# A change to a kernel

A Trainium2 kernel in raw Bass. Each change is traced through the code before it is run; then its result is given, and at the end why.

## The inputs

From the reference program:

~~~python
kernel_name = 'mk_seq_postln_d2_jaxref_r8_b3aab1'
~~~

The reference program's inputs, by name, type and shape:

~~~text
L0_attn_x: float32 [16, 256, 128]
L0_attn_W_state: float32 [128, 128]
L0_attn_b_state: float32 [128]
L0_attn_W_gate: float32 [128, 128]
L0_attn_b_gate: float32 [128]
L0_ffn_gate_w: float32 [8, 128]
L0_ffn_shared_gate: float32 [256, 128]
L0_ffn_shared_up: float32 [256, 128]
L0_ffn_shared_down: float32 [128, 256]
L0_ffn_r_gate: float32 [8, 256, 128]
L0_ffn_r_up: float32 [8, 256, 128]
L0_ffn_r_down: float32 [8, 128, 256]
L1_attn_Wq_w: float32 [128, 128]
L1_attn_Wq_b: float32 [128]
L1_attn_Wk_w: float32 [128, 128]
L1_attn_Wk_b: float32 [128]
L1_attn_Wv_w: float32 [128, 128]
L1_attn_Wv_b: float32 [128]
L1_attn_Wo_w: float32 [128, 128]
L1_attn_Wo_b: float32 [128]
L1_attn_Ww_w: float32 [16, 128]
L1_attn_Ww_b: float32 [16]
L1_attn_Wr_w: float32 [16, 128]
L1_attn_Wr_b: float32 [16]
L1_ffn_Wqkv: float32 [6, 128, 3072]
L1_ffn_q_scale: float32 [6, 64]
L1_ffn_k_scale: float32 [6, 64]
L1_ffn_Wo: float32 [6, 1024, 128]
L1_ffn_ln_g: float32 [6, 128]
L1_ffn_ln_b: float32 [6, 128]
L1_ffn_W1: float32 [6, 128, 682]
L1_ffn_b1: float32 [6, 682]
L1_ffn_W2: float32 [6, 341, 128]
L1_ffn_b2: float32 [6, 128]
~~~

## The kernel

This version passes the check below. Parts that the changes do not touch are left out, as marked.

~~~python
from contextlib import ExitStack
import numpy as np
import concourse.bass as bass
from concourse import mybir
F32 = mybir.dt.float32
F32R = mybir.dt.float32r
I32 = mybir.dt.int32
ALU = mybir.AluOpType
ACT = mybir.ActivationFunctionType
X_AX = mybir.AxisListType.X
P = 128
NB, NT, C = 16, 256, 128
NC, W = 8, 32
N = NB * W
DEPTH, HEADS, DH = 6, 16, 64
INNER = HEADS * DH
DI = 341
FB = [128, 128, 85]
E = 8
MAGIC = 1597463007.0
RANK = {"x": -4, "a": -3, "n": -2.5, "b": -2, "c": -1, "p": -0.5, "e": 0.5, "w": 1, "f": 5, "f1": 1, "f2": 2, "soon": 0.15}
class Tok:
    __slots__ = ("q", "at", "t")
    def __init__(self, q, at, t):
        self.q, self.at, self.t = q, at, t
class Queue:
    def __init__(self, sem):
        self.sem, self.ops, self.clock = sem, [], 0.0
    def __call__(self, fn, cost, *after):
        start = max([self.clock] + [t.t + (0.13 if t.q is self else 0.2) for t in flat(after)])
        self.clock = start + cost
        tok = Tok(self, len(self.ops), self.clock)
        self.ops.append((fn, after))
        return tok
class Dmas:
    def __init__(self, sem):
        self.sem, self.n = sem, 0
def flat(after):
    for t in after:
        if isinstance(t, (list, tuple)):
            yield from flat(t)
        elif t is not None:
            yield t
def count_up(queues):
    named = {q: set() for q in queues}
    for q in queues:
        for _, after in q.ops:
            for t in flat(after):
                if t.q in named:
                    named[t.q].add(t.at)
    value = {}
    for q in queues:
        for n, at in enumerate(sorted(named[q])):
            value[(q, at)] = n + 1
    return value
def play(q, eng, value):
    seen = {}
    for i, (fn, after) in enumerate(q.ops):
        need = {}
        for t in flat(after):
            v = value[(t.q, t.at)] if isinstance(t.q, Queue) else t.at
            need[t.q] = max(v, need.get(t.q, 0))
        for src, v in need.items():
            if seen.get(src, 0) < v:
# ... lines 65 to 67 left out
        if (q, i) in value:
            ins.then_inc(q.sem, 1)
def take_turns(lanes, known):
    ahead = {}
    lanes = list(lanes)
    for g in list(lanes):
        ahead[g] = next(g, None)
    while True:
        best = None
        for g in lanes:
            if ahead[g] is None:
                continue
            rank, q, needs = ahead[g]
            t = q.clock
            for n in needs:
                if isinstance(n, Ring):
                    n = n.soonest()
                elif isinstance(n, tuple):
                    n = known.get(n, False)
                if n is False:
                    t = None
                    break
                for x in flat([n]):
                    t = max(t, x.t + (0.13 if x.q is q else 0.2))
            if t is not None and (best is None or (t, rank) < best[:2]):
                best = (t, rank, g)
        if best is None:
            assert all(ahead[g] is None for g in lanes), [ahead[g] for g in lanes]
            return
        soon = best[0] + RANK["soon"]
        for g in lanes:
            if ahead[g] is None or g is best[2]:
                continue
            rank, q, needs = ahead[g]
            if rank >= best[1]:
                continue
            t = q.clock
            for n in needs:
                if isinstance(n, Ring):
                    n = n.soonest()
                elif isinstance(n, tuple):
                    n = known.get(n, False)
                if n is False:
                    t = None
                    break
                for x in flat([n]):
                    t = max(t, x.t + (0.13 if x.q is q else 0.2))
            if t is not None and t <= soon:
                best = (t, rank, g)
        ahead[best[2]] = next(best[2], None)
class Ring:
    def __init__(self, bank, banks):
        self.bank, self.free_now, self.readers = bank, list(banks), {b: [] for b in banks}
    def when(self, b):
        return max([t.t for t in flat(self.readers[b])], default=0.0)
    def soonest(self):
        if not self.free_now:
            return False
        return self.readers[min(self.free_now, key=self.when)]
    def take(self):
        b = min(self.free_now, key=self.when)
        self.free_now.remove(b)
        return b, self.bank[b], self.readers[b]
    def free(self, b, *readers):
        self.readers[b] = list(readers)
        self.free_now.append(b)
def columns(sizes):
    at, out = 0, {}
    for name, n in sizes:
        out[name] = slice(at, at + n)
        at += n
    return out, at
KC, KC_N = columns([("ident", 128), ("center", 128), ("heads", 16), ("mean", 1), ("rank", 8), ("mask", 3 * 64)])
WA, WA_N = columns([("ws", 128), ("wg", 128), ("router", 8), ("sg", 256), ("su", 256), ("sd", 256),
                    ("eg", E * 256), ("eu", E * 256), ("ed", E * 256)])
WB, WB_N = columns([("wq", 128), ("wk", 128), ("ww", 128), ("wr", 128), ("wv", 8 * 128), ("wo", 128), ("perm", 8 * 128)])
BA, BA_N = columns([("bs", 1), ("bg", 1), ("bq", 1), ("bk", 1), ("bw", 1), ("br", 1), ("bv", 8), ("bo", 1)])
def program(nc, x_d, kc_d, wa_d, wb_d, ba_d, tab_d, qs_d, wqkv_d, wo_d, w1_d, w2_d, vec_d, out_d, keep_d):
    with ExitStack() as ctx:
        def sb(name, shape, dt=F32):
            return ctx.enter_context(nc.sbuf_tensor(name, shape, dt))
        def sem(name):
            return ctx.enter_context(nc.semaphore(name))
        bank = [ctx.enter_context(nc.psum_tensor(f"bank{i}", [P, 512], F32)) for i in range(8)]
        pe, dv, ac, po = (Queue(sem(n)) for n in ("s_pe", "s_dv", "s_ac", "s_po"))
        sp = Queue(sem("s_sp"))
        def size(ap):
            n = 1
            for d in ap.shape[1:]:
                n *= d
            return n
        def dma(group, out, in_, *after):
            group.n += 16
            k = sp(lambda e: e.dma_start(out, in_).then_inc(group.sem, 16) and None, 0.65, *after)
            return Tok(group, group.n, k.t + 2.0)
        def mm(out, l, r, *after, st=True, sp_=True):
            n, m = size(r), size(l)
            cost = 0.048 if m <= 64 else max(0.107, n * 2 * 2 / 2400)
            return pe(lambda e: e.matmul(out, l, r, start=st, stop=sp_), cost, *after)
        def mm3(out, l, r, *after):
            for n, (a, b) in enumerate(((0, 0), (1, 0), (0, 1))):
                k = pe(lambda e, a=a, b=b, n=n: e.matmul(out, l[a], r[b], start=n == 0, stop=n == 2), size(r[b]) / 2400, *after)
            return k
        def tr(out, in_, *after):
            return pe(lambda e: e.transpose(out, in_, kc[:, KC["ident"]]), 0.107, *after)
        def act(out, in_, f, *after, scale=1.0, bias=0.0):
            return ac(lambda e: e.activation(out, in_, f, scale=scale, bias=bias), 0.06 + size(out) / 1200, *after)
        def tt(q, out, a, b, op, *after):
            n = size(out)
            return q(lambda e: e.tensor_tensor(out, a, b, op), 0.066 + n / 960 if q is dv else 0.1 + 0.00175 * n if n > 512 else 0.1 + 0.0021 * n, *after)
        def stt(out, a, s, b, op0, op1, *after):
            return dv(lambda e: e.scalar_tensor_tensor(out, a, s, b, op0, op1), 0.1 + size(out) / 960, *after)
        def ts(out, a, s1, s2, op0, op1, *after):
            cost = 0.066 + size(out) / 960
            if op1 is None:
                return dv(lambda e: e.tensor_scalar(out, a, s1, None, op0), cost, *after)
            return dv(lambda e: e.tensor_scalar(out, a, s1, s2, op0, op1), cost, *after)
        def red(out, in_, op, *after):
            return dv(lambda e: e.tensor_reduce(out, in_, axis=X_AX, op=op), 0.066 + size(in_) / 960, *after)
        kc = sb("kc", [P, KC_N])
# ... lines 188 to 192 left out
        wqkv = sb("wqkv", [P, 2, 3 * INNER], F32R)
# ... lines 194 to 198 left out
        tab = sb("tab", [P, 2, 4, DH])
        qsb = sb("qsb", [P, 2, 4, DH])
        halo = sb("halo", [P, 2, NB])
        zero = sb("zero", [P, NB])
        xs = sb("xs", [P, 2, 2, N], F32R)
        sq = sb("sq", [P, 2, 512])
        m1 = sb("m1", [P, 4, 512])
        m2 = sb("m2", [P, 2, 512])
        ss = sb("ss", [P, 2, 32])
        nw = sb("nw", [P, 2, 3, 32])
        qT = sb("qT", [P, 2, 8, P])
        S = sb("S", [P, 2, 1024])
        On = sb("On", [P, 1, 1024])
        OT = sb("OT", [P, 2, 8, P])
        vst = sb("vst", [P, 2, 512])
        P2 = sb("P2", [P, 8, P])
        mx = sb("mx", [P, 2, 2, 16])
# ... lines 216 to 231 left out
        g_tab = [Dmas(sem(f"d_tab{i}")) for i in range(2)]
# ... lines 233 to 246 left out
        def rsqrt(rank, a, y, t, *after):
            n = size(a) / 960 + 0.066
            k = dv(lambda e: e.tensor_scalar(t.bitcast(I32), a.bitcast(I32), 1, None, ALU.logical_shift_right), n, *after)
            yield rank, dv, [k]
            k = dv(lambda e: e.tensor_scalar(y.bitcast(I32), t.bitcast(I32), -1.0, MAGIC, ALU.mult, ALU.add), n, k)
            for _ in range(3):
                yield rank, dv, [k]
                k = tt(dv, t, y, y, ALU.mult, k)
                yield rank, dv, [k]
                k = stt(t, t, -0.5, a, ALU.mult, ALU.mult, k)
                yield rank, dv, [k]
                k = stt(y, t, 1.5, y, ALU.add, ALU.mult, k)
            return k
        LN = [(lc[:, :], ls[:, :]), (gg[:, 0, :], gg[:, 1, :]), (hh[:, 0, :], hh[:, 1, :])]
        def layernorm(rank, ring, b, src, src_ready, last, busy):
            bc, bs = LN[b]
            yield rank, pe, [ring, src_ready]
            i, pb, free = ring.take()
            k = mm(pb[:, :], kc[:, KC["center"]], src, free, src_ready, t_kc)
            yield rank, ac, [k, busy]
            a1 = act(bc, pb[:, :], ACT.Copy, k, busy)
            a2 = act(bs, pb[:, :], ACT.Square, k, busy)
            ring.free(i, a1, a2)
            yield rank, pe, [ring, a2]
            i, pb, free = ring.take()
            for j in range(4):
                k = mm(pb[:, j:j + 1], bs[:, 128 * j:128 * j + 128], kc[:, KC["mean"]], a2, free)
            yield rank, dv, [k]
            k = ts(lv[:, b, :], pb[:, 0:4], 1e-5, None, ALU.add, None, k)
            ring.free(i, k)
            yield rank, dv, [k]
            k = yield from rsqrt(rank, lv[:, b, :], lr[:, b, 0, :], lr[:, b, 1, :], k)
            yield rank, pe, [ring, k]
            i, pb, free = ring.take()
            for j in range(4):
                k2 = mm(pb[:, 128 * j:128 * j + 128], lr[:, b, 0, j:j + 1].to_broadcast([P, P]), ident, k, free)
            yield rank, dv, [k2, a1]
            k = last(bc, pb[:, :], [k2, a1])
            ring.free(i, k)
            return k
        ringA = Ring(bank, range(8))
        V = lambda i: big0[:, 1024 + 512 * i:1536 + 512 * i]
# ... lines 289 to 305 left out
        t_zero = dv(lambda e: e.memset(zero[:, :], 0.0), 0.1)
        st = {}
        def K(when, *key):
            return key if when else None
# ... lines 310 to 342 left out
        def first_norm():
            for c in range(NC):
                yield c, dv, [("hist", c)]
                k1 = stt(rA, tg, 1.0, hist[c % 2], ALU.add, ALU.mult, st["hist", c], st["kg", c], st.get(("x1", c - 1)))
                st["u0", c] = k1
                yield c, dv, [k1]
                k2 = stt(rA, rA, 0.5, xin[c % 2], ALU.mult, ALU.add, k1)
                st["u1", c] = k2
                yield c, dv, [K(c >= 2, "x1_read", c - 2)]
                last = lambda xc, rstd, w: tt(dv, x1[c % 2], xc, rstd, ALU.mult, w, st.get(("x1_read", c - 2)))
                st["x1", c] = yield from layernorm(c, ringA, 0, rA, k2, last, st.get(("x1", c - 1)))
# ... lines 354 to 402 left out
        def gated(rank, h, was, g, u):
            (ig, pg, kg), (iu, pu, ku) = g, u
            yield rank, ac, [kg, was]
            ka = act(h, pg[:, :], ACT.Tanh, kg, was, scale=0.5)
            yield rank, dv, [ka]
            k = stt(h, h, 1.0, pg[:, :], ALU.add, ALU.mult, ka, kg)
            ringA.free(ig, k)
            yield rank, dv, [k, ku]
            k = stt(h, h, 0.5, pu[:, :], ALU.mult, ALU.mult, k, ku)
            ringA.free(iu, k)
            return k
        def shared():
            for c in range(NC):
                for f in range(2):
                    got = []
                    for w in ("sg", "su"):
                        yield c, pe, [ringA, ("x1", c)]
                        i, pb, free = ringA.take()
                        w0 = WA[w].start + 128 * f
                        got.append((i, pb, mm(pb[:, :], wa[:, w0:w0 + 128], x1[c % 2], free, st["x1", c])))
                    yield c, ac, [K(c, "hs_read", c - 1)]
                    st["hs", c, f] = yield from gated(c, hs[f], st.get(("hs_read", c - 1)), *got)
# ... lines 425 to 476 left out
        def fast_weights():
            for c in range(NC):
# ... lines 479 to 482 left out
                def project(w, f, out, scale, bias, extra=None):
                    yield c, pe, [ringA, ready]
                    i, pb, free = ringA.take()
                    k = mm(pb[:, :], wb[w], x, free, ready)
                    yield c, ac, [k, done]
                    k1 = act(out, pb[:, :], f, k, done, half, scale=scale, bias=bias)
                    k2 = act(extra, pb[:, :], ACT.Square, k, done, scale=1.0, bias=bias) if extra is not None else None
                    ringA.free(i, k1, k2)
                    return k1, k2
# ... lines 492 to 511 left out
                out = []
                for n, (s, w, d) in enumerate(((q_s, kq, qn), (k_s, kk, kw))):
                    yield c, pe, [ringA, k]
                    i, pb, free = ringA.take()
                    for j in range(4):
                        a = 128 * (4 * n + j)
                        k2 = mm(pb[:, 128 * j:128 * j + 128], wide[:, a:a + 128], ident, k, free)
                    st["wide_read"] = k2
                    yield c, dv, [k2]
                    out.append(tt(dv, d, s, pb[:, :], ALU.mult, k2, w, done))
                    ringA.free(i, out[-1])
                yield c, dv, [out[1], kw_]
                kn = stt(kw, tw, 1.0, kw, ALU.add, ALU.mult, kw_, out[1])
                yield c, pe, [ringA]
                ia, acc, acc_free = ringA.take()
                ahead = None
                for r in range(9):
                    nxt = None
                    if r < 8:
                        yield c, pe, [ringA]
                        i, pb, free = ringA.take()
                        v0 = 128 * r
                        k = mm(pb[:, :], wb["wv"][:, v0:v0 + 128], x, free, ready)
                        pr = m1[:, r % 2, :]
                        yield c, dv, [k]
                        b1 = BA["bv"].start + r
                        k = stt(pr, pb[:, :], ba[:, b1:b1 + 1], kw, ALU.add, ALU.mult, k, kn)
                        ringA.free(i, k)
                        yield c, dv, [k]
                        k = red(Ar[:, r % 2, :], pr.rearrange("p (s t) -> p t s", s=NB), ALU.add, k, st.get(("Ar", r % 2)))
                        z = zr[r % 2]
                        yield c, po, [k]
# ... lines 544 to 547 left out
                    if ahead is not None:
                        r0, z0_, k0 = ahead
                        yield c, pe, [k0]
                        p0 = 128 * r0
                        ka = mm(acc[:, :], wb["perm"][:, p0:p0 + 128], z0_, k0, acc_free, st=(r0 == 0), sp_=(r0 == 7))
                        st["zr", r0 % 2] = ka
                    ahead = nxt
                yield c, dv, [ka, kr_]
                k = stt(tq, tq, 1.0, acc[:, :], ALU.add, ALU.mult, ka, kr_)
                ringA.free(ia, k)
                yield c, pe, [ringA, k]
                i, pb, free = ringA.take()
                k = mm(pb[:, :], wb["wo"], tq, free, k)
                st["fw_done"] = k
# ... lines 562 to 566 left out
                k = st["x", c] = yield from layernorm(c, ringA, 2, rC, k, last, st.get(("x", c - 1)))
                dma(g_keep, keep_d[:, c, :], Xr[:, c, :], k)
        take_turns([recurrence(), first_norm(), router(), shared(), experts(), fast_weights()], st)
        print("ESTA", [round(q.clock) for q in (pe, dv, ac, po, sp)])
        phase = [Tok(q, len(q.ops) - 1, q.clock) for q in (pe, dv, ac, po)]
        t_keep = Tok(g_keep, g_keep.n, sp.clock + 2.0)
        kT = big0[:, :].rearrange("p (r b s t) -> p r b s t", r=8, b=NB, s=2)
        V2 = big1[:, :].rearrange("p (b n) -> p b n", b=NB)
        z0 = po(lambda e: e.memset(big0[:, :], 0.0), 7.0, phase)
        z1 = po(lambda e: e.memset(big1[:, :], 0.0), 7.0, phase)
        rg = Ring(bank, [0, 1, 2, 3])
        for b in rg.readers:
            rg.readers[b] = phase
        L = {}
        units = [(l, c) for l in range(DEPTH) for c in range(NC)]
        tiles = [(u, i) for u in range(len(units)) for i in range(4)]
        NG, NU = len(tiles), len(units)
        t_vec = dma(g_vec, vec[:, :, :], vec_d)
        for c in range(NC):
            L["X", -1, c] = st["x", c]
        def load_rest(l):
            L["wo", l] = dma(g_wo, wo[:, :, :], wo_d[l], L.get(("wo_read", l - 1)), phase)
        def load_ffn(l):
            w = [L.get(("ffn_read", l - 1)), phase]
            dma(g_ffn, w1[:, :], w1_d[l], w)
            L["ffn", l] = dma(g_ffn, w2[:, :, :], w2_d[l], w)
        def shifted(rank, dst, c, kind, *after):
            v = Xr[:, c, :].rearrange("p (b t) -> p b t", b=NB)
            d = dst.rearrange("p (b t) -> p b t", b=NB)
            edge = zero if c == 0 else halo[:, kind, :]
            yield rank, ac, list(flat(after))
            a = [act(dst[0:64, :], Xr[0:64, c, :], ACT.Copy, *after)]
            yield rank, ac, []
            a.append(act(d[64:128, :, 1:W], v[64:128, :, 0:W - 1], ACT.Copy, *after))
            yield rank, ac, []
            a.append(act(d[64:128, :, 0], edge[64:128, :], ACT.Copy, *after, L.get(("halo", kind)), t_zero))
            yield rank, ac, [a[-1]]
            L["halo", kind] = act(halo[64:128, kind, :], v[64:128, :, W - 1], ACT.Copy, *after, a[-1])
            return a + [L["halo", kind]]
        def lane_x():
            for u, (l, c) in enumerate(units):
                rank = 4 * u + RANK["x"]
                hi, lo = xs[:, u % 2, 0, :], xs[:, u % 2, 1, :]
                wide = lambda ap: ap.rearrange("p (b t) -> p b t", b=NB)
                v = wide(Xr[:, c, :])
                edge = zero if c == 0 else halo[:, 0, :]
                after = [L.get(("xs_read", u - 2)), L.get(("X", l - 1, c)), phase, L.get(("halo", 0)), t_zero]
                parts = [(hi[0:64, :], lo[0:64, :], Xr[0:64, c, :]),
                         (wide(hi)[64:128, :, 1:W], wide(lo)[64:128, :, 1:W], v[64:128, :, 0:W - 1]),
                         (wide(hi)[64:128, :, 0], wide(lo)[64:128, :, 0], edge[64:128, :])]
                ks = []
                for h, d, src in parts:
                    yield rank, ac, [("X", l - 1, c), K(u >= 2, "xs_read", u - 2)]
                    after[1] = L["X", l - 1, c]
                    k = act(h, src, ACT.Copy, after)
                    yield rank, dv, [k]
                    ks += [k, tt(dv, d, src, h, ALU.subtract, k, after)]
                yield rank, ac, [ks[-1]]
                L["halo", 0] = act(halo[64:128, 0, :], v[64:128, :, W - 1], ACT.Copy, ks)
                L["xs", u] = ks + [L["halo", 0]]
        def lane_weights():
            n6 = 0
            for l in range(DEPTH):
                rank = 4 * NC * l - 3.5
                for n in range(6):
                    cols, raw = slice(512 * n, 512 * n + 512), stage[:, n6 % 2, :]
                    yield rank, sp, [L.get(("stage", n6 % 2))]
                    k = dma(g_big[n6 % 2], raw, wqkv_d[l, :, cols], L.get(("stage", n6 % 2)), phase)
                    yield rank, ac, [k, K(l, "qkv_read", l - 1, n)]
                    k1 = act(wqkv[:, 0, cols], raw, ACT.Copy, k, L.get(("qkv_read", l - 1, n)), phase)
                    yield rank, dv, [k1]
                    k2 = tt(dv, wqkv[:, 1, cols], raw, wqkv[:, 0, cols], ALU.subtract, k, k1, L.get(("qkv_read", l - 1, n)), phase)
                    L["stage", n6 % 2] = [k1, k2]
                    L["wqkv", l, n] = [k1, k2]
                    n6 += 1
        def lane_tables():
            kq = None
            for u, (l, c) in enumerate(units):
                rank = 4 * u - 4
                if c == 0:
                    yield rank, sp, []
                    kq = dma(g_qs[l % 2], qsb[:, l % 2, :, :], qs_d[l], L.get(("tab", u - 1)), phase)
                yield rank, sp, [K(u >= 2, "tab_read", u - 2)]
                k = dma(g_tab[u % 2], tab[:, u % 2, :, :], tab_d[c], L.get(("tab_read", u - 2)), phase)
                yield rank, po, [k, kq]
                L["tab", u] = tt(po, tab[:, u % 2, :, :], tab[:, u % 2, :, :], qsb[:, l % 2, :, :], ALU.mult, k, kq)
        def lane_a():
            for g, (u, i) in enumerate(tiles):
                l, c = units[u]
                rank = g + RANK["a"]
                if g == 0:
                    load_rest(0)
                    load_ffn(0)
                xt = [xs[:, u % 2, n, 128 * i:128 * i + 128] for n in range(2)]
                prods = []
                for part in range(4):
                    isk, h8 = part // 2, part % 2
                    yield rank, pe, [rg, ("xs", u), ("wqkv", l, part)]
                    ib, pb, free = rg.take()
                    k = mm3(pb[:, :], xt, [wqkv[:, n, 512 * part:512 * part + 512] for n in range(2)], free, L["xs", u],
                            L["wqkv", l, part])
                    if i == 3 and c == NC - 1:
                        L["qkv_read", l, part] = k
                    s3 = part % 2
                    yield rank, ac, [k, K(4 * g + part >= 2, "sq", 4 * g + part - 2)]
                    ks = act(sq[:, s3, :], pb[:, :], ACT.Square, k, L.get(("sq", 4 * g + part - 2)))
                    ct, sn = tab[:, u % 2, 2 * isk, :], tab[:, u % 2, 2 * isk + 1, :]
                    o1 = m1[:, part, :].rearrange("p (h d) -> p h d", d=DH)
                    o2 = m2[:, s3, :].rearrange("p (h d) -> p h d", d=DH)
                    pv = pb[:, :].rearrange("p (h d) -> p h d", d=DH)
                    yield rank, dv, [ks, ("tab", u), K(g, "m1", g - 1, part)]
                    k1 = tt(dv, o1, pv, ct.unsqueeze(1).to_broadcast([P, 8, DH]), ALU.mult, k, ks, L["tab", u],
                            L.get(("m1", g - 1, part)))
                    yield rank, dv, [L.get(("m2", s3))]
                    k2 = tt(dv, o2[:, :, 0:32], pv[:, :, 32:64], sn[:, 0:32].unsqueeze(1).to_broadcast([P, 8, 32]), ALU.mult,
                            L.get(("m2", s3)))
                    k2 = tt(dv, o2[:, :, 32:64], pv[:, :, 0:32], sn[:, 32:64].unsqueeze(1).to_broadcast([P, 8, 32]), ALU.mult)
                    rg.free(ib, ks, k2)
                    yield rank, dv, [K(g, "rot", g - 1)]
                    kr = red(ss[:, g % 2, 8 * part:8 * part + 8], sq[:, s3, :].rearrange("p (h d) -> p h d", d=DH), ALU.add, ks,
                             L.get(("ss", g % 2)))
                    L["sq", 4 * g + part] = kr
                    yield rank, po, [k2]
                    ka = tt(po, m1[:, part, :], m1[:, part, :], m2[:, s3, :], ALU.add, k1, k2)
                    L["m2", s3] = ka
                    prods.append(ka)
                L["prods", g] = (kr, prods)
                if i == 3:
                    L["tab_read", u] = k2
                for par in range(2):
                    yield rank, pe, [rg, ("wqkv", l, 4 + par)]
                    ib, pb, free = rg.take()
                    col = 2 * INNER + 512 * par
                    k = mm3(pb[:, :], xt, [wqkv[:, n, col:col + 512] for n in range(2)], free, L["wqkv", l, 4 + par])
                    if i == 3 and c == NC - 1:
                        L["qkv_read", l, 4 + par] = k
                    yield rank, ac, [k, K(g, "v", g - 1)]
                    kv = act(vst[:, par, :], pb[:, :], ACT.Copy, k, L.get(("v", g - 1)))
                    rg.free(ib, kv)
                    rows = 64 * par + 32 * (c % 2)
                    yield rank, sp, [kv, K(g >= 4, "av", g - 4)]
                    for b in range(4):
                        kd = dma(g_v[g % 4], V2[rows:rows + 32, 4 * i + b, :], vst[32 * b:32 * b + 32, par, :], kv, z1,
                                 L.get(("av", g - 4)))
                L["v", g] = kd
                if i == 3:
                    L["xs_read", u] = k
        def lane_n():
            for g in range(NG):
                rank = g + RANK["n"]
                yield rank, dv, [("prods", g), K(g >= 2, "rot", g - 2)]
                kr, prods = L["prods", g]
                nm, y, t = (nw[:, g % 2, n, 0:32] for n in range(3))
                k = ts(nm, ss[:, g % 2, :], 1e-24, None, ALU.max, None, kr, L.get(("nw", g % 2)))
                L["ss", g % 2] = k
                yield rank, dv, [k]
                k = yield from rsqrt(rank, nm, y, t, k)
                ready = []
                for part, ka in enumerate(prods):
                    o1 = m1[:, part, :].rearrange("p (h d) -> p h d", d=DH)
                    rb = y[:, 8 * part:8 * part + 8].unsqueeze(2).to_broadcast([P, 8, DH])
                    yield rank, po, [k, ka]
                    ready.append(tt(po, o1, o1, rb, ALU.mult, k, ka))
                    L["rot", g, part] = ready[-1]
                L["nw", g % 2] = ready[-1]
                L["rot", g] = ready
        def lane_b():
            for g, (u, i) in enumerate(tiles):
                l, c = units[u]
                rank = g + RANK["b"]
                done = []
                for part in range(4):
                    isk, h8 = part // 2, part % 2
                    yield rank, pe, [rg, ("rot", g, part)]
                    ib, pb, free = rg.take()
                    for j in range(4):
                        k = tr(pb[:, 128 * j:128 * j + 128], m1[:, part, 128 * j:128 * j + 128], free, L["rot", g, part])
                    L["m1", g, part] = k
                    if isk:
                        d = kT[:, 4 * h8:4 * h8 + 4, 4 * i:4 * i + 4, c % 2, :]
                        yield rank, ac, [k, z0, K(g >= 4, "sim", g - 4)]
                        for j in range(4):
                            a = act(d[:, j], pb[:, 128 * j:128 * j + 128].rearrange("p (b t) -> p b t", b=4), ACT.Copy, k, z0,
                                    L.get(("sim", g - 4)))
                    else:
                        yield rank, ac, [k, K(g >= 2, "sim", g - 2)]
                        a = act(qT[:, g % 2, 4 * h8:4 * h8 + 4, :], pb[:, :].rearrange("p (r t) -> p r t", r=4), ACT.Copy, k,
                                L.get(("sim", g - 2)))
                    rg.free(ib, a)
                    done.append(a)
                L["T", g] = done
        def lane_c():
            for g, (u, i) in enumerate(tiles):
                l, c = units[u]
                rank = g + RANK["c"]
                msk = kc[:, KC["mask"]].rearrange("p (v k) -> p v k", v=3)[:, 0 if c == 0 else 1 + c % 2, :]
                s = g % 2
                Sv = S[:, s, :].rearrange("p (r q k) -> p q r k", q=2, r=8)
                S16 = S[:, s, :].rearrange("p (h k) -> p h k", h=16)
                yield rank, pe, [("T", g), K(g, "masked", g - 1)]
                for r in range(8):
                    for par in range(2):
                        rows = slice(64 * par, 64 * par + 64)
                        for b in range(4):
                            k = mm(bank[4 + par][32 * b:32 * b + 32, 64 * r:64 * r + 64], qT[rows, s, r, 32 * b:32 * b + 32],
                                   kT[rows, r, 4 * i + b, :, :].rearrange("p s t -> p (s t)"), L["T", g],
                                   L.get(("masked", g - 1)), z0)
                L["sim", g] = k
                ka = []
                for par in range(2):
                    pv = bank[4 + par][:, :].rearrange("p (r k) -> p r k", r=8)
                    yield rank, dv, [k, K(g >= 2, "S", g - 2)]
                    ka.append(tt(dv, Sv[:, par], pv, msk.unsqueeze(1).to_broadcast([P, 8, 64]), ALU.add, k,
                                 L.get(("S", g - 2)), phase))
                L["masked", g] = ka
                yield rank, dv, ka
                k = red(mx[:, s, 0, :], S16, ALU.max, ka)
                yield rank, po, [k]
                k = tt(po, S16, S16, mx[:, s, 0, :].unsqueeze(2).to_broadcast([P, 16, 64]), ALU.subtract, k)
                yield rank, ac, [k]
                kx = act(S[:, s, :], S[:, s, :], ACT.Exp, k)
                L["exp", g] = kx
                yield rank, dv, [kx]
                k = red(mx[:, s, 1, :], S16, ALU.add, kx)
                L["summed", g] = k
                yield rank, dv, [k]
                L["sum", g] = dv(lambda e, s=s: e.reciprocal(rs[:, s, 0, :], mx[:, s, 1, :]), 0.2, k, L.get(("On", g - 2)))
        def lane_p():
            for g in range(NG):
                rank = g + RANK["p"]
                ko = []
                for h in range(2):
                    yield rank, pe, [rg, ("exp", g)]
                    ib, pb, free = rg.take()
                    for j in range(4):
                        r = 4 * h + j
                        k = tr(pb[:, 128 * j:128 * j + 128], S[:, g % 2, 128 * r:128 * r + 128], free, L["exp", g])
                    yield rank, ac, [k, K(g, "av", g - 1)]
                    ko.append(act(P2[:, 4 * h:4 * h + 4, :], pb[:, :].rearrange("p (r t) -> p r t", r=4), ACT.Copy, k,
                                  L.get(("av", g - 1))))
                    rg.free(ib, ko[-1])
                yield rank, dv, [("summed", g)]
                L["S", g] = [k, L["summed", g]]
                L["P2", g] = ko
        def lane_d():
            for g, (u, i) in enumerate(tiles):
                s = g % 2
                ko = []
                yield g, pe, [("P2", g), ("v", g), K(g, "On", g - 1)]
                for r in range(8):
                    for par in range(2):
                        rows = slice(64 * par, 64 * par + 64)
                        for b in range(4):
                            k = mm(bank[6 + par][32 * b:32 * b + 32, 64 * r:64 * r + 64], P2[rows, r, 32 * b:32 * b + 32],
                                   V2[rows, 4 * i + b, 64 * r:64 * r + 64], L["P2", g], L["v", g], L.get(("On", g - 1)), z1)
                L["av", g] = k
                for par in range(2):
                    yield g, dv, [k, ("sum", g), K(g, "OnT", g - 1)]
                    o = On[:, 0, :].rearrange("p (r q d) -> p r q d", q=2, d=DH)[:, :, par, :]
                    rb = rs[:, s, 0, :].rearrange("p (r q) -> p q r", q=2)[:, par].unsqueeze(2).to_broadcast([P, 8, DH])
                    ko.append(tt(dv, o, bank[6 + par][:, :].rearrange("p (r d) -> p r d", d=DH), rb, ALU.mult, k, L["sum", g],
                                 L.get(("OnT", g - 1))))
                L["On", g] = ko
        def lane_e():
            for g in range(NG):
                ko = []
                rank = g + RANK["e"]
                for h8 in range(2):
                    yield rank, pe, [rg, ("On", g)]
                    ib, pb, free = rg.take()
                    for j in range(4):
                        r = 4 * h8 + j
                        k = tr(pb[:, 128 * j:128 * j + 128], On[:, 0, 128 * r:128 * r + 128], free, L["On", g])
                    yield rank, ac, [k, K(g >= 2, "OT_read", g - 2)]
                    a = act(OT[:, g % 2, 4 * h8:4 * h8 + 4, :], pb[:, :].rearrange("p (r t) -> p r t", r=4), ACT.Copy, k,
                            L.get(("OT_read", g - 2)))
                    rg.free(ib, a)
                    ko.append(a)
                L["OnT", g] = k
                L["OT", g] = ko
        def lane_w():
            for g, (u, i) in enumerate(tiles):
                l, c = units[u]
                rank = g + RANK["w"]
                yield rank, pe, [rg, ("OT", g), ("wo", l)]
                ib, pb, free = rg.take()
                for r in range(8):
                    k = mm(pb[:, 0:128], wo[:, r, :], OT[:, g % 2, r, :], free, L["OT", g], L["wo", l], st=(r == 0),
                           sp_=(r == 7))
                L["OT_read", g] = k
                L["wo_read", l] = k
                if i == 3 and c == NC - 1 and l + 1 < DEPTH:
                    load_rest(l + 1)
                xv = Xr[:, c, 128 * i:128 * i + 128]
                yield rank, dv, [k]
                k = tt(dv, xv, pb[:, 0:128], xv, ALU.add, k, L["xs", u], L["X", l - 1, c])
                rg.free(ib, k)
                L["res", g] = k
        def lane_f():
            for u, (l, c) in enumerate(units):
                rank = 4 * u + RANK["f"]
                v = lambda n, rows=P, l=l: vec[0:rows, l, n:n + 1]
                yield rank, ac, [("res", 4 * u + i) for i in range(4)]
                ready = [L["res", 4 * u + i] for i in range(4)]
                a = yield from shifted(rank, x2s[:, :], c, 1, ready, L.get("x2s_read"))
                def last(xc, rstd, w):
                    return tt(dv, xn[:, :], xc, rstd, ALU.mult, w, L.get("xn_read"))
                k = yield from layernorm(rank, rg, 0, x2s[:, :], a, last, L.get("ln"))
                L["x2s_read"] = L["ln"] = k
                yield rank, ac, [k]
                kn = act(xn[:, :], xn[:, :], ACT.Identity, k, t_vec, scale=v(7), bias=v(8))
                kgs = []
                for f, rows in enumerate(FB):
                    yield rank + RANK["f1"], pe, [rg, kn, ("ffn", l)]
                    ig, pg, free = rg.take()
                    kg = mm(pg[0:rows, :], w1[:, DI + 128 * f:DI + 128 * f + rows], xn[:, :], free, kn, L["ffn", l])
                    yield rank + RANK["f1"], ac, [kg]
                    kgs.append(act(gg[0:rows, f, :], pg[0:rows, :], ACT.Gelu, kg, L.get(("gg", f)), bias=v(3 + f, rows)))
                    rg.free(ig, kgs[-1])
                kh = []
                for f, rows in enumerate(FB):
                    yield rank + RANK["f1"], pe, [rg]
                    ia, pa, free = rg.take()
                    ka = mm(pa[0:rows, :], w1[:, 128 * f:128 * f + rows], xn[:, :], free)
                    yield rank + RANK["f1"], dv, [ka, kgs[f], L.get("hh_read")]
                    k = stt(hh[0:rows, f, :], pa[0:rows, :], v(f, rows), gg[0:rows, f, :], ALU.add, ALU.mult, ka, kgs[f],
                            L.get("hh_read"))
                    L["gg", f] = k
                    rg.free(ia, k)
                    kh.append(k)
                L["xn_read"] = ka
                yield rank + RANK["f2"], pe, [rg, *kh]
                ib, pb, free = rg.take()
                for f, rows in enumerate(FB):
                    k = mm(pb[:, :], w2[0:rows, f, :], hh[0:rows, f, :], free, kh, st=(f == 0), sp_=(f == 2))
                L["hh_read"] = L["ffn_read", l] = k
                if c == NC - 1 and l + 1 < DEPTH:
                    load_ffn(l + 1)
                yield rank + RANK["f2"], dv, [k]
                k = stt(Xr[:, c, :], pb[:, :], v(6), Xr[:, c, :], ALU.add, ALU.add, k, a, ready)
                rg.free(ib, k)
                L["X", l, c] = k
                if l == DEPTH - 1:
                    kd = dma(g_back[c % 2], back, keep_d[:, c, :], t_keep, L.get("back"), L["stage", 0])
                    yield rank + RANK["f2"], dv, [k, kd]
                    k = tt(dv, Xr[:, c, :], Xr[:, c, :], back, ALU.add, k, kd)
                    L["back"] = k
                    end = lambda xc, rstd, w, c=c: tt(dv, Xr[:, c, :], xc, rstd, ALU.mult, w)
                    k = yield from layernorm(rank + RANK["f2"], rg, 0, Xr[:, c, :], k, end, L["ln"])
                    L["ln"] = k
                    dma(g_out, out_d[:, c, :], Xr[:, c, :], k)
        take_turns([lane_weights(), lane_tables(), lane_d(), lane_p(), lane_c(), lane_b(), lane_n(), lane_a(), lane_x(), lane_e(), lane_w(), lane_f()], L)
        sp(lambda e: None, 0.0, Tok(g_out, g_out.n, 0.0), Tok(g_keep, g_keep.n, 0.0))
        print("EST", [round(q.clock) for q in (pe, dv, ac, po, sp)])
        value = count_up([pe, dv, ac, po, sp])
        block = ctx.enter_context(nc.Block())
        def play_dma(q, eng):
            seen = {}
            for fn, after in q.ops:
                for t in flat(after):
                    v = value[(t.q, t.at)] if isinstance(t.q, Queue) else t.at
                    if seen.get(t.q, 0) < v:
                        eng.wait_ge(t.q.sem, v)
                        seen[t.q] = v
                fn(eng)
        @block.sync
        def _(eng):
            play_dma(sp, eng)
        @block.tensor
        def _(eng):
            play(pe, eng, value)
        @block.vector
        def _(eng):
            play(dv, eng, value)
        @block.scalar
        def _(eng):
            play(ac, eng, value)
        @block.gpsimd
        def _(eng):
            play(po, eng, value)
def shape_constants():
# ... lines 948 to 958 left out
    kc[:, KC["rank"]] = np.arange(8, 0, -1)
    low = f(-np.finfo(f).max)
    a, b = (n % W)[:, None], np.arange(W)[None, :]
    cur, prev = np.where(b <= a, f(0), low), np.where(b >= a, f(0), low)
    none = np.full((P, W), low, f)
    kc[:, KC["mask"]] = np.concatenate([cur, none, cur, prev, prev, cur], 1)
    half = np.arange(0, DH, 2, dtype=f)
    inv = (f(1.0) / np.power(f(10000.0), half / f(DH))).astype(f)
    t = np.arange(NT, dtype=f)
    fr = t[:, None] * inv[None, :]
    fr = np.concatenate([fr, fr], -1).astype(np.float64)
    base = ((half + f(0.4 * DH)) / f(1.4 * DH)).astype(f)
    power = (t - f(NT // 2)) / f(W // 2)
    sc = np.power(base[None, :].astype(np.float64), power[:, None].astype(np.float64))
    sc = np.concatenate([sc, sc], -1)
    sign = np.concatenate([-np.ones(DH // 2), np.ones(DH // 2)])
    tabs = np.stack([8.0 * np.cos(fr) * sc, 8.0 * np.sin(fr) * sc * sign, np.cos(fr) / sc, np.sin(fr) / sc * sign])
    tabs = tabs.reshape(4, NC, W, DH).transpose(2, 0, 1, 3)
    return kc, perm, np.tile(tabs, (4, 1, 1, 1)).astype(f)
def kernel(**inputs):
# ... lines 979 to 982 left out
    kc, perm, tabs = shape_constants()
    rot = lambda w, r: np.concatenate([np.roll(w[8 * h:8 * h + 8], -r, 0) for h in range(16)])
    A = lambda n: a["L1_attn_" + n]
    down = lambda w: w.T.reshape(2, 128, 128).transpose(1, 0, 2).reshape(128, 256)
# ... lines 987 to 1007 left out
    B = lambda n: a["L1_ffn_" + n]
# ... lines 1009 to 1012 left out
    wqkv = np.concatenate([B("Wqkv")[:, :, :2 * INNER], wv], 2)
# ... lines 1014 to 1029 left out
    for n, v in arrays.items():
        v = np.ascontiguousarray(v)
        ins["in_" + n] = v
        args.append(nc.dram_tensor("in_" + n, v.shape, F32, kind="ExternalInput").ap())
    out = nc.dram_tensor("out", (C, NC, N), F32, kind="ExternalOutput").ap()
    keep = nc.dram_tensor("keep", (C, NC, N), F32, kind="Internal").ap()
# ... lines 1036 to 1040 left out
~~~

## The check

Each version is built for the chip and then run in the instruction-level simulator with its race detector on. The run must end, and the outputs must be finite and agree with the reference within bounds. A version can fail by a data race, a semaphore race, a deadlock, NaN or inf, wrong values, a read of memory that it has not written, or a refusal by the build. The simulator fills memory that was never written with NaN and refuses most reads of bytes that still belong to an earlier tile.

## Change 1, to the kernel above

~~~diff
--- before.py
+++ after.py
@@ -18,7 +18,7 @@
 FB = [128, 128, 85]
 E = 8
 MAGIC = 1597463007.0
-RANK = {"x": -4, "a": -3, "n": -2.5, "b": -2, "c": -1, "p": -0.5, "e": 0.5, "w": 1, "f": 5, "f1": 1, "f2": 2, "soon": 0.15}
+RANK = {"x": -4, "a": -3, "v": -2, "n": -2.5, "b": -2, "c": -1, "p": -0.5, "e": 0.5, "w": 1, "f": 5, "f1": 1, "f2": 2, "soon": 0.15}
 class Tok:
     __slots__ = ("q", "at", "t")
     def __init__(self, q, at, t):
@@ -577,7 +577,7 @@
         rg = Ring(bank, [0, 1, 2, 3])
         for b in rg.readers:
             rg.readers[b] = phase
-        L = {}
+        L, where = {}, {}
         units = [(l, c) for l in range(DEPTH) for c in range(NC)]
         tiles = [(u, i) for u in range(len(units)) for i in range(4)]
         NG, NU = len(tiles), len(units)
@@ -646,34 +646,42 @@
                 if c == 0:
                     yield rank, sp, []
                     kq = dma(g_qs[l % 2], qsb[:, l % 2, :, :], qs_d[l], L.get(("tab", u - 1)), phase)
-                yield rank, sp, [K(u >= 2, "tab_read", u - 2)]
-                k = dma(g_tab[u % 2], tab[:, u % 2, :, :], tab_d[c], L.get(("tab_read", u - 2)), phase)
+                yield rank, sp, [K(u >= 2, "tab_read", u - 2, h) for h in range(2)]
+                k = dma(g_tab[u % 2], tab[:, u % 2, :, :], tab_d[c], L.get(("tab_read", u - 2, 0)), L.get(("tab_read", u - 2, 1)), phase)
                 yield rank, po, [k, kq]
                 L["tab", u] = tt(po, tab[:, u % 2, :, :], tab[:, u % 2, :, :], qsb[:, l % 2, :, :], ALU.mult, k, kq)
         def lane_a():
+            load_rest(0)
+            load_ffn(0)
             for g, (u, i) in enumerate(tiles):
                 l, c = units[u]
                 rank = g + RANK["a"]
-                if g == 0:
-                    load_rest(0)
-                    load_ffn(0)
                 xt = [xs[:, u % 2, n, 128 * i:128 * i + 128] for n in range(2)]
-                prods = []
-                for part in range(4):
-                    isk, h8 = part // 2, part % 2
-                    yield rank, pe, [rg, ("xs", u), ("wqkv", l, part)]
+                for part in range(6):
+                    room = K(g, "m1", g - 1, part) if part < 4 else K(g, "vst", g - 1, part - 4)
+                    yield rank, pe, [rg, ("xs", u), ("wqkv", l, part), room]
                     ib, pb, free = rg.take()
-                    k = mm3(pb[:, :], xt, [wqkv[:, n, 512 * part:512 * part + 512] for n in range(2)], free, L["xs", u],
-                            L["wqkv", l, part])
+                    col = 512 * part
+                    k = mm3(pb[:, :], xt, [wqkv[:, n, col:col + 512] for n in range(2)], free, L["xs", u], L["wqkv", l, part])
+                    L["proj", g, part] = k
+                    where[g, part] = ib, pb
                     if i == 3 and c == NC - 1:
                         L["qkv_read", l, part] = k
-                    s3 = part % 2
-                    yield rank, ac, [k, K(4 * g + part >= 2, "sq", 4 * g + part - 2)]
-                    ks = act(sq[:, s3, :], pb[:, :], ACT.Square, k, L.get(("sq", 4 * g + part - 2)))
+                if i == 3:
+                    L["xs_read", u] = k
+        def lane_rotate(half):
+            for g, (u, i) in enumerate(tiles):
+                rank = g + RANK["a"]
+                for part in range(half, 4, 2):
+                    isk, s3 = part // 2, part % 2
+                    yield rank, ac, [("proj", g, part)]
+                    (ib, pb), k = where[g, part], L["proj", g, part]
                     ct, sn = tab[:, u % 2, 2 * isk, :], tab[:, u % 2, 2 * isk + 1, :]
                     o1 = m1[:, part, :].rearrange("p (h d) -> p h d", d=DH)
                     o2 = m2[:, s3, :].rearrange("p (h d) -> p h d", d=DH)
                     pv = pb[:, :].rearrange("p (h d) -> p h d", d=DH)
+                    yield rank, ac, [k, L.get(("sq", s3))]
+                    ks = act(sq[:, s3, :], pb[:, :], ACT.Square, k, L.get(("sq", s3)))
                     yield rank, dv, [ks, ("tab", u), K(g, "m1", g - 1, part)]
                     k1 = tt(dv, o1, pv, ct.unsqueeze(1).to_broadcast([P, 8, DH]), ALU.mult, k, ks, L["tab", u],
                             L.get(("m1", g - 1, part)))
@@ -682,43 +690,41 @@
                             L.get(("m2", s3)))
                     k2 = tt(dv, o2[:, :, 32:64], pv[:, :, 0:32], sn[:, 32:64].unsqueeze(1).to_broadcast([P, 8, 32]), ALU.mult)
                     rg.free(ib, ks, k2)
-                    yield rank, dv, [K(g, "rot", g - 1)]
+                    if i == 3 and part >= 2:
+                        L["tab_read", u, half] = k2
+                    yield rank, dv, []
                     kr = red(ss[:, g % 2, 8 * part:8 * part + 8], sq[:, s3, :].rearrange("p (h d) -> p h d", d=DH), ALU.add, ks,
-                             L.get(("ss", g % 2)))
-                    L["sq", 4 * g + part] = kr
+                             L.get(("ss", g - 2)))
+                    L["sq", s3] = kr
                     yield rank, po, [k2]
                     ka = tt(po, m1[:, part, :], m1[:, part, :], m2[:, s3, :], ALU.add, k1, k2)
                     L["m2", s3] = ka
-                    prods.append(ka)
-                L["prods", g] = (kr, prods)
-                if i == 3:
-                    L["tab_read", u] = k2
+                    L["rotated", g, part] = (kr, ka)
+        def lane_v():
+            for g, (u, i) in enumerate(tiles):
+                l, c = units[u]
+                rank = g + RANK["v"]
                 for par in range(2):
-                    yield rank, pe, [rg, ("wqkv", l, 4 + par)]
-                    ib, pb, free = rg.take()
-                    col = 2 * INNER + 512 * par
-                    k = mm3(pb[:, :], xt, [wqkv[:, n, col:col + 512] for n in range(2)], free, L["wqkv", l, 4 + par])
-                    if i == 3 and c == NC - 1:
-                        L["qkv_read", l, 4 + par] = k
-                    yield rank, ac, [k, K(g, "v", g - 1)]
-                    kv = act(vst[:, par, :], pb[:, :], ACT.Copy, k, L.get(("v", g - 1)))
+                    yield rank, ac, [("proj", g, 4 + par)]
+                    (ib, pb), k = where[g, 4 + par], L["proj", g, 4 + par]
+                    yield rank, ac, [k, K(g, "vst", g - 1, par)]
+                    kv = act(vst[:, par, :], pb[:, :], ACT.Copy, k, L.get(("vst", g - 1, par)))
                     rg.free(ib, kv)
                     rows = 64 * par + 32 * (c % 2)
                     yield rank, sp, [kv, K(g >= 4, "av", g - 4)]
                     for b in range(4):
                         kd = dma(g_v[g % 4], V2[rows:rows + 32, 4 * i + b, :], vst[32 * b:32 * b + 32, par, :], kv, z1,
                                  L.get(("av", g - 4)))
-                L["v", g] = kd
-                if i == 3:
-                    L["xs_read", u] = k
+                L["vst", g, 0] = L["vst", g, 1] = L["v", g] = kd
         def lane_n():
             for g in range(NG):
                 rank = g + RANK["n"]
-                yield rank, dv, [("prods", g), K(g >= 2, "rot", g - 2)]
-                kr, prods = L["prods", g]
+                yield rank, dv, [("rotated", g, part) for part in range(4)]
+                kr, prods = zip(*(L["rotated", g, part] for part in range(4)))
+                yield rank, dv, [*kr, K(g >= 2, "rot", g - 2)]
                 nm, y, t = (nw[:, g % 2, n, 0:32] for n in range(3))
                 k = ts(nm, ss[:, g % 2, :], 1e-24, None, ALU.max, None, kr, L.get(("nw", g % 2)))
-                L["ss", g % 2] = k
+                L["ss", g] = k
                 yield rank, dv, [k]
                 k = yield from rsqrt(rank, nm, y, t, k)
                 ready = []
@@ -915,7 +921,7 @@
                     k = yield from layernorm(rank + RANK["f2"], rg, 0, Xr[:, c, :], k, end, L["ln"])
                     L["ln"] = k
                     dma(g_out, out_d[:, c, :], Xr[:, c, :], k)
-        take_turns([lane_weights(), lane_tables(), lane_d(), lane_p(), lane_c(), lane_b(), lane_n(), lane_a(), lane_x(), lane_e(), lane_w(), lane_f()], L)
+        take_turns([lane_weights(), lane_tables(), lane_d(), lane_p(), lane_c(), lane_b(), lane_n(), lane_rotate(0), lane_rotate(1), lane_v(), lane_a(), lane_x(), lane_e(), lane_w(), lane_f()], L)
         sp(lambda e: None, 0.0, Tok(g_out, g_out.n, 0.0), Tok(g_keep, g_keep.n, 0.0))
         print("EST", [round(q.clock) for q in (pe, dv, ac, po, sp)])
         value = count_up([pe, dv, ac, po, sp])
~~~

### Trace

1. Hunks in order.
   - `RANK` gains `"v": -2`.
   - `L = {}` becomes `L, where = {}, {}`.
   - `lane_tables` waits on two keys, `("tab_read", u - 2, h)`. This touches `tab` and `g_tab`.
   - `lane_a` now only issues six projections per tile: `wqkv`, `xs` and ring banks 0-3.
   - `lane_rotate(half)` takes over the rotation of parts `half` and `half+2`: `sq`, `m1`, `m2`, `ss`, and freeing of banks.
   - `lane_v` takes over the copy to `vst` and the DMAs to `V2` on `g_v`.
   - `lane_n` gathers four `("rotated", g, part)` values and writes `L["ss", g]`.
   - `take_turns` receives the three new lanes.

2. Names and types. `K(g, "m1", g - 1, part)` yields a tuple key or None. In `take_turns` a tuple is looked up once with `known.get(n, False)`, and the value is flattened by `flat([n])`. The value at `("rotated", g, part)` is the tuple `(kr, ka)`, which `flat` accepts. `zip(*(...))` over four pairs gives `kr` and `prods` as tuples of four. `[*kr, K(...)]` holds bare tokens, so no tuple of tokens is mistaken for a key. `where[g, part]` is set in `lane_a` with no yield after `L["proj", g, part]`, so a rotator that sees "proj" finds it. Names close.

3. Projection. For part 4, `col = 2048`, the old `2 * INNER`; part 5 gives 2560, ending at 3072, the width of `wqkv`. Waits are `free`, `L["xs", u]` and `L["wqkv", l, part]`; `lane_weights` writes n = 0..5 for each layer. `L["qkv_read", l, part]` is now set for all six parts in one line. `xs_read` is the token of part 5 of i = 3, the last matmul reading that slot, and matmuls complete in program order by the Trainium skill's TensorE page. The xs slot is protected.

4. Does a bank get reused before its readers end? Tile 0, part 0: `take` gives a bank, `mm3` fills it, Square reads it after `k`, then DVE reads it in `k1` and two `k2` operations. `rg.free(ib, ks, k2)` names the ACT reader and the last DVE reader; `k1` precedes on the same strict FIFO. For V, `rg.free(ib, kv)` names the only reader. The next user passes `free` to its first matmul. No bank is in two hands.

5. `sq` and `m2` with two rotators interleaving. Lane 0 takes parts 0, 2 and lane 1 takes parts 1, 3, so `s3 = part % 2` equals `half`; each lane owns its slot. The Square waits on `L.get(("sq", s3))`, the preceding `kr` of that lane. The first `k2` waits on `L.get(("m2", s3))`, the preceding Pool add, while the second follows on the same queue. At g = 0 both are None, and at part 2 both name part 0's readers. Interleaving cannot mix slots.

6. `m1`. `k1` waits on `L.get(("m1", g - 1, part))`, and its yield demands that key for g > 0. That token is `lane_b`'s last transpose, which waits on "rot". Pool's add waits on `k1, k2`; `lane_n`'s multiply waits on `k, ka`. The order is write, add, multiply, transpose, next write.

7. `ss` is the suspicious one: `L.get(("ss", g - 2))` sits behind `yield rank, dv, []`, so could the key be absent and the wait drop silently? For g = 2, part 0, the same lane has already passed the yield on `("m1", 1, 0)`. That key comes from `lane_b` for tile 1, after `("rot", 1, 0)`, set by `lane_n` after `L["ss", 1]`. `lane_n` goes in order, so `L["ss", 0]` exists. The chain holds for every g up to 191 because the m1 yield is unconditional for g > 0. The four reductions write disjoint 8-column ranges, and `ts` waits on all four `kr`.

8. `tab`. Lane `half` sets `("tab_read", u, half)` at i = 3, part `half + 2`, its last reader of unit u. The DMA for u waits on both halves of u - 2, and the yield makes both present. The Pool multiply waits on `k, kq`, and `k1` waits on `L["tab", u]`; `k2` comes later in that lane on the same queue. The `qsb` load is unchanged.

9. `vst` and `g_v`. For g = 0, eight DMAs take `g_v[0]` to 128, and the last token is at that full total. `L["vst", 0, 0]` and `L["vst", 0, 1]` are both that token, so overwriting either half at g = 1 waits until all eight finished. No intermediate value is awaited, which meets the Trainium skill's DMA rule that only the full count means landed. At g = 4, group 0 is reused after `av` of tile 0, itself after `L["v", 0]`. The `V2` writes keep `z1` and `av` of g - 4.

10. Can the schedule jam on four banks, tripping the assert? Parts 0-3 take a bank only when `room` says m1 of g - 1 was transposed; the rotator then needs only its own earlier slots and `tab`, neither using the ring, so four held banks all drain. Part 4 is copied and freed at once, since room was "vst". Part 5 may stay held: `lane_v` does par 0's DMAs first, behind `av` of g - 4. `lane_a` then cannot take another V bank until "vst" of g exists, so one bank is stuck at most.

11. Other holders: `lane_p` awaiting `av` of its previous tile, `lane_e` awaiting `OT_read` of two tiles back, `lane_b` awaiting "sim". Take `lane_e` stuck at tile e. `On` of e+1 needs `OnT` of e, so `av` reaches e+1 and `lane_p` sticks at e+3. "S" then stops `lane_c` after sim of e+5 at most (its matmuls precede the S yield), and `lane_b` would stick holding a bank only for tile e+8. But `lane_v` sticks at e+6 on `av` of e+2, and `lane_a` at part 4 of e+7, so `lane_b` never reaches e+8. Three banks are stuck at most, and the fourth serves `lane_w`, which releases `lane_e`. `lane_f` frees each bank through operations whose inputs already exist. No jam is found.

12. Runtime deadlock: every waited token already exists when an operation is appended, so the append order satisfies all queues, SP included. `load_rest(0)` and `load_ffn(0)` still run before `lane_a`'s first yield.

13. Arithmetic, operands and engines are unchanged; Pool touches only `m1`, `m2` and `tab` in SBUF. The omitted lines of `play` and `fast_weights` carry nothing changed here.

14. Weighing: no fault found. The riskiest access is the `ss` reduction behind an empty yield, closed by `yield rank, dv, [ks, ("tab", u), K(g, "m1", g - 1, part)]`. Next is the part 5 bank, bounded by the "vst" room test. A pass is forecast.

Verdict before the run: it passes the check (chance of passing: 90 in 100).

### Result

The version failed with a data race.

~~~text
RaceCondition: Single-core race (core 0)
WRITE(xs) without proper synchronization with prior op READ(xs) which is PE instruction #1604, but this WRITE is only synchronized with PE instructions through #1601.
Prior Instruction I-4656 :  PE Matmult out=[dt.float32@bank0_set:[[512, 128], [1, 512]]] in=[dt.float32r@wqkv_set+5632:[[6144, 128], [1, 512]], dt.float32r@xs_set+384:[[2048, 128], [1, 128]]] start_tensor_calc=False stop_tensor_calc=True tile_size=(128, 128) tile_position=(0, 0)  update:S[s_pe]++1
Current Instruction I-63190 : ACT Activation wait:S[s_ac]>=480 out=[dt.float32r@xs_set:[[2048, 64], [1, 512]]] in=[dt.float32@Xr_set+1024:[[4096, 64], [1, 512]], 0, 1, 0] func=ActivationFunctionType.Copy  update:S[s_ac]++1
~~~

## Trying a fix

The message's ACT Copy writes `xs` slot 0 from `Xr_set+1024`, so c = 2 and u = 2. PE #1604 reads `xs_set+384` and `wqkv_set+5632` (3072 + 2560): i = 3, part 5, unit 0; #1601 ends part 4. `lane_x` builds `after` with `L.get(("xs_read", u - 2))` before its yield; the key was still absent, so the entry stayed None, and only `after[1]` is refreshed. Before, `xs_read` was published after `kv`, whose ACT wait covered part 5. Now `lane_a` sets `L["xs_read", u] = k` before `lane_v` issues that copy, so the unwaited write comes first. Step 3 missed this. A repair must look up the token after the yield. Delaying publication would only restore an accidental cover. The other entries of `after` are already published or refreshed.

~~~diff
--- before.py
+++ after.py
@@ -618,4 +618,5 @@
                 for h, d, src in parts:
                     yield rank, ac, [("X", l - 1, c), K(u >= 2, "xs_read", u - 2)]
+                    after[0] = L.get(("xs_read", u - 2))
                     after[1] = L["X", l - 1, c]
                     k = act(h, src, ACT.Copy, after)
~~~

The yield guarantees `xs_read` for u >= 2, so the refreshed entry makes ACT and DVE writes wait for the last matmul on the slot. The token precedes its waiter in append order, so no cycle arises. Remaining risks are older: `lane_c` looks up `("On", g - 2)` without a yield for that key, and changed timing could expose it or another lost accidental wait. These look unlikely, so a pass is expected. Chance of passing: 85 in 100.

The patched version passed the check.

The run confirms that the refreshed `after[0]` clears the race; the patched version was not run on a chip. The patch cures the fault and gives up no printed part of the change. "#1601 ends part 4" is only likely: `take_turns` may put another lane's matmul between parts 4 and 5. The reciprocal in `lane_c`, whose `L.get(("On", g - 2))` has no `yield` on that key, raised no fault in this run; the printed yields alone do not show that the key always exists by then.

## Why change 1 failed

The deciding rule is the code's: `L.get` returns what exists when it is called, and a later `yield` on the key holds back the append without adding a wait to the instruction. Before the change, the wait that V's copy carried on ACT protected the write. The Trainium skill's architecture page says that engines synchronise only through semaphores and calls unsynchronised access a real hazard, so a chip could project overwritten `xs` data (not run).

The trace in hindsight. Step 3 went wrong: "The xs slot is protected." It checked that `xs_read` names the last reader, but never opened the writer in `lane_x` to see whether that token reaches the `act`. It took the naming of the right token for a wait by the writer.

Step 1 recorded that V's copy left `lane_a`, yet no step listed what that copy had ordered.

Step 7 asked the right question, whether an `L.get` can silently drop a wait, but only of `ss`. Step 12 is true of tokens that were attached and says nothing about one that came back None, so it could not support the pass in step 14. Step 14 was also wrong to rank `ss` as the riskiest access: that one was closed, and `xs` was open. Step 13's list of what Pool touches is too short: Pool also reads `qsb` in `lane_tables` and `nw` in `lane_n`, and works on `S` in `lane_c`; all of these are in SBUF, so the failure did not turn on it. Neither run contradicts the jam analysis of steps 10 and 11; the patched version ran to its end.

To carry over. When a change records a "read done" token earlier, or moves an instruction that waited on it to another lane, open every consumer of that key and check at which point its `L.get` is evaluated. A key in the `yield` orders the appending only; where the instruction overwrites what the token's reader reads, in this kernel its own `after` must hold the token, unless another wait already covers it.
